# A change to a kernel

A Trainium2 kernel in raw Bass. Each change is traced through the code before it is run; then its result is given, and at the end why.

## The inputs

From the reference program:

~~~python
kernel_name = 'mk_xattn_ffn_d1_seqx_r4_b780c4'
~~~

The reference program's inputs, by name, type and shape:

~~~text
x: float32 [1, 2048, 256]
ctx_1024: float32 [1, 1601, 256]
L0_xattn_Wq: float32 [256, 256]
L0_xattn_bq: float32 [256]
L0_xattn_Wk: float32 [256, 256]
L0_xattn_bk: float32 [256]
L0_xattn_Wv: float32 [256, 256]
L0_xattn_bv: float32 [256]
L0_xattn_Wo: float32 [256, 256]
L0_xattn_bo: float32 [256]
L0_ffn_w1: float32 [1024, 256]
L0_ffn_b1: float32 [1024]
L0_ffn_w2: float32 [256, 1024]
L0_ffn_b2: float32 [256]
~~~

## The kernel

This version passes the check below. Parts that the changes do not touch are left out, as marked.

~~~python
from contextlib import ExitStack
import numpy as np
import concourse.bass as bass
from concourse import mybir
F32 = mybir.dt.float32
BF16 = mybir.dt.bfloat16
F32R = mybir.dt.float32r
ALU = mybir.AluOpType
ACT = mybir.ActivationFunctionType
AX = mybir.AxisListType
P = 128
D = 256
DC = D // P
T = 2048
S = 1601
F = 1024
FB = F // P
BANK = 512
# ... lines 19 to 21 left out
PAIRS = TILES // 2
SB = -(-S // P)
S_LAST = S - (SB - 1) * P
SC = -(-S // BANK)
S_EVEN = S + S % 2
WIDTH = S // SC - S // SC % 2
CHUNKS = [(c * WIDTH, WIDTH if c < SC - 1 else S - c * WIDTH) for c in range(SC)]
QUADS = [(g, min(g + 4, SB)) for g in range(0, SB, 4)]
NT = len(QUADS)
DV = D + 1
SCALE = float(D) ** -0.5
EPS = 1e-5
LOWEST = -3.4028234e38
MAGIC = 12582912.0
# ... lines 36 to 42 stand in the diff
LAST_ROUND = PAIRS + 2
class Count:
    def __init__(self, per_round):
        self.per_round, self.before, self.loop = per_round, 0, None
    def next(self):
        n = self.before
        self.before += 1
        return n if self.loop is None else (self.loop - LOOP[0]) * self.per_round + n
# ... lines 51 to 55 left out
        self.before = self.entry + self.per_round * (LOOP[1] - LOOP[0])
def rounds(engine, do_round, counts=()):
# ... lines 58 to 67 left out
def build(nc, x, ctx, Wq, bq, Wk, bk, Wv, bv, Wo, bo, w1, b1, w2, b2, out):
    x_rows = x.rearrange("a t d -> (a t) d")
    out_rows = out.rearrange("a t d -> (a t) d")
    ctx_rows = ctx.rearrange("a s d -> (a s) d")
    with ExitStack() as stack:
        def sb(name, shape, dt=F32):
            return stack.enter_context(nc.sbuf_tensor(name, shape, dt))
        def sem(name):
            return stack.enter_context(nc.semaphore(name))
        score = [stack.enter_context(nc.psum_tensor(f"score{c}", [P, BANK], F32)) for c in range(SC)]
        turn = [stack.enter_context(nc.psum_tensor(f"turn{c}", [P, BANK], F32)) for c in range(2)]
        result = [stack.enter_context(nc.psum_tensor(f"result{c}", [P, BANK], F32)) for c in range(2)]
        prep = turn + result
        with ExitStack() as early:
            def early_sb(name, shape, dt=F32):
                return early.enter_context(nc.sbuf_tensor(name, shape, dt))
            w1_sb = early_sb("w1_sb", [P, FB, D])
            w2_sb = early_sb("w2_sb", [P, DC, F])
            W_rows = {n: early_sb(f"w_{n}", [P, DC, D]) for n in "qkvo"}
            ctx_high = early_sb("ctx_high", [P, DC, S_EVEN], F32R)
        y2 = sb("y2", [P, 2, F])
        g_usual = sb("g", [P, 2, F])
        g_last = sb("g_last", [P, 2, F])
        y1, o_sb, x2_kept, x2b = (sb(n, [P, 2, D]) for n in ("y1", "o_sb", "x2_kept", "x2b"))
        y2T = sb("y2T", [P, FB, 2 * P], BF16)
# ... lines 93 to 100 stand in the diff
        w2T = sb("w2T", [P, FB, D], BF16)
        bq_col, bk_col, bv_col = (sb(n, [P, DC]) for n in ("bq_col", "bk_col", "bv_col"))
        bo_bc = sb("bo_bc", [P, D])
        bvo_bc = sb("bvo_bc", [P, D])
        b1_bc = sb("b1_bc", [P, F])
        b2_bc = sb("b2_bc", [P, D])
        ident = sb("ident", [P, P])
        ones = sb("ones", [P, P])
        wsum = sb("wsum", [P, 2])
        wmean = sb("wmean", [P, 2])
        winv = sb("winv", [P, 2])
        minus_half = sb("minus_half", [P, 2])
        minus_one = sb("minus_one", [P, 2])
        magic_col = sb("magic_col", [P, 1])
# ... lines 115 to 130 stand in the diff
        s_sb = sb("s_sb", [P, 2, S])
        cand = sb("cand", [P, 2, CAND])
# ... lines 133 to 137 left out
        doubt_row = sb("doubt_row", [P, P])
        doubtful = sb("doubtful", [1, 2], mybir.dt.int32)
# ... lines 140 to 145 stand in the diff
        x_res = sb("x_res", [P, 2, D])
        x2 = sb("x2", [P, 2, D])
# ... lines 148 to 151 left out
        row1 = sb("row1", [P, ROW1, 2])
        g_sq = sb("g_sq", [P, F], BF16)
# ... lines 154 to 200 stand in the diff
        def taken_out(j, u):
            left = PAIRS - 1 - j if isinstance(j, int) else PAIRS
            return j * RESULTS + (7 if left == 0 else 13 if left == 1 else 10) + u
        waits_passed = {"pool": sem("pool_waits_passed"), "dve": sem("dve_waits_passed")}
        def wait_apart(engine, semaphore, value):
            engine.wait_ge(semaphore, value)
            if not isinstance(value, int):
                engine.sem_inc(waits_passed["pool" if engine.engine == nc.gpsimd.engine else "dve"], 1)
        block = stack.enter_context(nc.Block())
        @block.sync
# ... lines 211 to 227 stand in the diff
            sp.dma_start(w2_sb[:, :, :], w2.rearrange("(c p) f -> p c f", p=P)).then_inc(wff_in, 16)
            for u in range(2):
                sp.dma_start(x_res[:, u, :], x_rows[u * P:(u + 1) * P, :]).then_inc(x_res_in[u], 16)
            def load_x(j):
                for u in range(2):
                    sp.wait_ge(xn_ready, j * 2 + u - 1)
                    sp.dma_start(x_in[:, u, :], x_rows[bass.ds((j * 2 + u) * P, P), :]).then_inc(x_in_done, 16)
            def load_residual(t, u):
                sp.wait_ge(x2_step, (t - 2) * X2S + 2)
                sp.dma_start(x_res[:, u, :], x_rows[bass.ds(t * P, P), :]).then_inc(x_res_in[u], 16)
# ... lines 238 to 252 left out
        def _(pool):
# ... lines 254 to 311 left out
            def row_scales_2(j):
# ... lines 313 to 316 left out
                def step(ins):
                    ins.then_inc(row2_step, 1)
# ... lines 319 to 321 left out
                step(pool.tensor_scalar(mean_sq, g_ssq[:, :], 1.0 / F, EPS, ALU.mult, ALU.add))
                step(pool.tensor_tensor(r, mean_sq, minus_half[:, :], ALU.pow))
                step(pool.tensor_tensor(z, r, g_max[:, :], ALU.mult))
                step(pool.tensor_scalar(step_size, z, 1e-5, 1.0 / 127.0, ALU.max, ALU.mult))
                step(pool.tensor_tensor(inverse, step_size, minus_one[:, :], ALU.pow))
# ... lines 327 to 347 stand in the diff
                if 1 <= stage and stage + 1 < PAIRS:
                    split_queries(r + 1)
# ... lines 350 to 356 stand in the diff
                    quantise_1(r - 1)
# ... lines 358 to 370 left out
        def _(act):
            def taken(n, dst, src, **how):
                act.wait_ge(prep_ready, n + 1)
                act.activation(dst, src, ACT.Identity, **how).then_inc(prep_taken, 1)
            def bank(n):
                return prep[n % 4]
            def copy_scores(t, u, c):
# ... lines 378 to 434 stand in the diff
                k = turns.before % 2
                act.wait_ge(turned, turns.next() + 1)
                src = turn[k][0:dst.shape[0], 0:cols]
                if parts > 1:
                    src = src.rearrange("p (b n) -> p b n", b=parts)
                if bias is None:
                    act.activation(dst, src, ACT.Copy).then_inc(turn_taken, 1)
                else:
                    act.activation(dst, src, ACT.Identity, bias=bias).then_inc(turn_taken, 1)
            def take_weights(q):
                lo, hi = QUADS[q]
                rows = P if hi < SB else S_LAST
                take_turn(pT[0:rows, lo * P:hi * P], (hi - lo) * P)
            def do_round(r, stage):
                if 1 <= stage < PAIRS:
                    act.wait_ge(p_ready, r * 2)
# ... lines 451 to 468 stand in the diff
                if stage >= 2:
# ... lines 470 to 472 left out
                    for u in range(2):
# ... lines 474 to 476 left out
                        act.activation(g_sq[:, :], g_of(stage - 2)[:, u, :], ACT.Square,
                                       accum_out=g_ssq[:, u:u + 1]).then_inc(g_sq_ready, 1)
# ... lines 479 to 492 left out
                if stage >= 2:
                    act.wait_ge(row2_step, (r - 1) * ROW2)
                    for u in range(2):
                        act.activation(y2[:, u, :], g_of(stage - 2)[:, u, :], ACT.Identity, scale=row2[:, 5, u:u + 1],
                                       bias=magic_col[:, 0:1]).then_inc(y2_ready, 1)
                    for u in range(2):
                        for h in range(2):
# ... lines 500 to 505 stand in the diff
            def ln1_part_stats(j):
# ... lines 507 to 513 left out
            def candidates(t, u, part=0, parts=1):
                if part == 0:
                    wait_apart(dve, s_copied, (t + 1) * SC)
# ... lines 517 to 623 left out
            def hidden(j):
                dve.wait_ge(row1_step, (j + 1) * ROW1)
                for u in range(2):
                    for h in range(2):
                        bank, _ = take_result()
                        dve.scalar_tensor_tensor(g_of(j)[:, u, h * BANK:(h + 1) * BANK], bank[:, :], row1[:, 6, u:u + 1],
                                                 b1_bc[:, h * BANK:(h + 1) * BANK], ALU.mult,
                                                 ALU.add).then_inc(result_taken, 1)
            def gelu_max(j, u):
                dve.wait_ge(g_ready, j * 2 + u + 1)
                dve.tensor_reduce(g_max[:, u:u + 1], g_of(j)[:, u, :], AX.X, ALU.max,
                                  apply_absolute_value=True).then_inc(g_max_ready, 1)
            def output(j, u):
# ... lines 637 to 640 left out
                dve.scalar_tensor_tensor(o_sb[:, u, :], bank[:, 0:D], row2[:, 6, u:u + 1],
# ... lines 642 to 695 stand in the diff
                    best_8(r * 2, 0, 0)
# ... lines 697 to 767 left out
        def _(pe):
# ... lines 769 to 787 stand in the diff
                for k, (src, at) in enumerate(blocks):
# ... lines 789 to 811 stand in the diff
                if u or not isinstance(t, int) or t > 0:
                    pe.wait_ge(s_copied, (t - 1) * SC + c + 1)
                qs, cols = slice(u * P, (u + 1) * P), slice(at, at + n)
# ... lines 815 to 881 stand in the diff
                    ins = product_of_parts(bank[0:rows, at:at + D],
# ... lines 883 to 896 stand in the diff
                k, first = turns.before % 2, turns.loop is None and turns.before < 2
                n = turns.next()
                if not first:
                    pe.wait_ge(turn_taken, n - 1)
                return turn[k]
            def result_bank():
                k, first = results.before % 2, results.loop is None and results.before < 2
# ... lines 904 to 923 left out
            def turn_y2(u, h):
                bank = turn_bank()
                for k in range(4):
                    ins = pe.transpose(bank[:, k * P:(k + 1) * P], y2[:, u, (h * 4 + k) * P:(h * 4 + k + 1) * P],
                                       ident[:, :])
                ins.then_inc(turned, 1)
            def turn_pair(src):
                bank = turn_bank()
                for c in range(DC):
                    for u in range(2):
# ... lines 934 to 949 stand in the diff
                    for c in range(DC):
                        ins = pe.matmul(bank[:, :], y1T[:, c, u * P:(u + 1) * P],
                                        w1T[:, c, h * BANK:(h + 1) * BANK], start=(c == 0), stop=(c == DC - 1))
                    ins.then_inc(result_ready, 1)
            def do_round(r, stage):
                more, before, late = stage + 1 < PAIRS, 1 <= stage <= PAIRS, stage >= 2
                front = 1 <= stage and more
# ... lines 957 to 990 stand in the diff
                if stage < PAIRS:
                    pe.wait_ge(p_ready, r * 2 + 1)
                    turn_weights(0, 0)
                    landed_0 = turned_so_far()
                    turn_weights(0, 1)
                    landed_1 = turned_so_far()
# ... lines 997 to 1031 left out
                if 1 <= stage < PAIRS:
                    pe.wait_ge(y1_ready, r * 2)
                    turn_pair(y1)
                    y1_landed = turned_so_far()
                if more:
                    scores(r * 2 + 3, 1, 2)
                if 1 <= stage < PAIRS:
                    pe.wait_ge(turn_taken, y1_landed)
                    up(0)
                if more:
# ... lines 1042 to 1047 stand in the diff
def kernel(**inputs):
    from concourse import bacc
# ... lines 1050 to 1060 left out
~~~

## The check

Each version is built for the chip and then run in the instruction-level simulator with its race detector on. The run must end, and the outputs must be finite and agree with the reference within bounds. A version can fail by a data race, a semaphore race, a deadlock, NaN or inf, wrong values, a read of memory that it has not written, or a refusal by the build. The simulator fills memory that was never written with NaN and refuses most reads of bytes that still belong to an earlier tile. The race detector takes semaphore waits and drains, with what follows from them, as order. Queue order serves between TensorE's matmuls and transposes, except in the row-tile case below; on another engine it does not order a compute instruction's write after an earlier compute instruction's read, whatever the distance. It also counts as data races, when nothing orders them, two engines on one PSUM bank and 32-partition quadrant, reads included; two matmuls from different row tiles of one tiling mode into one bank and quadrant; and two Pool instructions in which different Q7 cores both read or both write the same 16 partitions, the cores being counted from each operand's start partition. A wait on an engine's compute instruction covers its earlier compute instructions. Most reads of SBUF or PSUM bytes last written under another tensor's name are refused, padding included.

## Change 1, to the kernel above

~~~diff
--- before.py
+++ after.py
@@ -36,7 +36,9 @@
 PIECE = 50
 PIECES = S // PIECE
 CAND = 8 * PIECES
-TURNS = 1 + 2 + NT + 4 + 1 + NT
+TURNS = 1 + NT + 4 + 1 + NT
+WEIGHT_TURNS = 8
+CTX_PIECE = 4
 RESULTS = 1 + 1 + 2 + 4
 ROW1, ROW2, X2S = 7, 7, 5
 LOOP = (2, PAIRS - 2)
@@ -93,8 +95,11 @@
         y1T = sb("y1T", [P, DC, 2 * P], BF16)
         def g_of(j):
             return g_last if isinstance(j, int) and j == PAIRS - 1 else g_usual
-        WT = {n: sb(f"wt_{n}", [P, DC, D]) for n in "qo"}
-        wk_high, wk_low = (sb(n, [P, DC, D], F32R) for n in ("wk_high", "wk_low"))
+        wo_T = sb("wo_T", [P, DC, D])
+        wq_sum, wq_shift = (sb(n, [P, DC]) for n in ("wq_sum", "wq_shift"))
+        wkq_high, wkq_low = (sb(n, [P, DC, D], F32R) for n in ("wkq_high", "wkq_low"))
+        k_bias = sb("k_bias", [P, DC])
+        abs_spare = sb("abs_spare", [P, FB * D], BF16)
         wvo_high, wvo_low = (sb(n, [P, DC, D], F32R) for n in ("wvo_high", "wvo_low"))
         bv_bc = sb("bv_bc", [P, DC, P])
         w1T = sb("w1T", [P, DC, F], BF16)
@@ -115,16 +120,13 @@
         unmagic_col = sb("unmagic_col", [P, 1])
         ctx_low = sb("ctx_low", [P, DC, S_EVEN], F32R)
         k_high = sb("k_high", [P, DC, S_EVEN], F32R)
-        with nc.sbuf_tensor("ctx_sb", [P, SB, D], F32) as ctx_sb:
-            pass
-        k_low = sb("k_low", [P, SB * D], F32R)[:, 0:DC * S_EVEN].rearrange("p (c s) -> p c s", c=DC)
+        k_low = sb("k_low", [P, DC, S_EVEN], F32R)
         vo = sb("vo", [P, SB, DV])
         x_in = sb("x_in", [P, 2, D])
         ln1_part = sb("ln1_part", [P, 2, 6])
         ln1_mv = sb("ln1_mv", [P, 2, 2])
         ln1_r = sb("ln1_r", [P, 2, 2])
         xn = sb("xn", [P, 2, D])
-        xnT = sb("xnT", [P, DC, 2 * P])
         q_full = sb("q_full", [P, DC, 2 * P])
         q_high = sb("q_high", [P, DC, 2 * P], F32R)
         q_low = sb("q_low", [P, DC, 2 * P], F32R)
@@ -140,6 +142,8 @@
         s_left = sb("s_left", [P, S])
         best_of_all = sb("best_of_all", [P, 8])
         neg_max = sb("neg_max", [P, 2])
+        with nc.sbuf_tensor("ctx_sb", [P, SB, D], F32) as ctx_sb:
+            pass
         e_all = sb("e_all", [P, 2, S])
         pT = sb("pT", [P, SB * P])
         inv_sum = sb("inv_sum", [P, 2])
@@ -154,47 +158,51 @@
         g_ssq = sb("g_ssq", [P, 2])
         g_max = sb("g_max", [P, 2])
         row2 = sb("row2", [P, ROW2, 2])
-        wqk_in, wvo_in, wff_in, bqk_in, bias_in = (sem(n) for n in ("wqk_in", "wvo_in", "wff_in", "bqk_in", "bias_in"))
-        ctx_in = [sem("ctx_in_0"), sem("ctx_in_1")]
+        wq_in, wk_in, wvo_in, bqk_in, bias_in = (sem(n) for n in ("wq_in", "wk_in", "wvo_in", "bqk_in", "bias_in"))
+        wff_in = sem("wff_in")
+        ctx_in = [sem(f"ctx_in_{k}") for k in range(-(-SB // CTX_PIECE))]
         x_in_done, stored = sem("x_in_done"), sem("stored")
         x_res_in = [sem("x_res_in_0"), sem("x_res_in_1")]
         bv_spread, doubt_cleared = sem("bv_spread"), sem("doubt_cleared")
         const_ready, ident_ready = sem("const_ready"), sem("ident_ready")
         prep_ready, prep_taken = sem("prep_ready"), sem("prep_taken")
         wsum_ready, ternary_ready, wscale_step = sem("wsum_ready"), sem("ternary_ready"), sem("wscale_step")
+        ternary_step = sem("ternary_step")
         ln1_step, ln1_row, xn_ready, q_high_ready = sem("ln1_step"), sem("ln1_row"), sem("xn_ready"), sem("q_high_ready")
-        wk_low_ready, ctx_low_ready, wvo_low_ready = sem("wk_low_ready"), sem("ctx_low_ready"), sem("wvo_low_ready")
-        k_low_ready, q_low_ready, first_q_ready = sem("k_low_ready"), sem("q_low_ready"), sem("first_q_ready")
+        wq_step, wkq_low_ready = sem("wq_step"), sem("wkq_low_ready")
+        ctx_low_ready, wvo_low_ready = sem("ctx_low_ready"), sem("wvo_low_ready")
+        k_low_ready, q_low_ready = sem("k_low_ready"), sem("q_low_ready")
         s_ready, s_copied, cand_ready, max_ready = sem("s_ready"), sem("s_copied"), sem("cand_ready"), sem("max_ready")
         topk_step, settle_step, general_step = sem("topk_step"), sem("settle_step"), sem("general_step")
         e_ready, masked, p_ready = sem("e_ready"), sem("masked"), sem("p_ready")
-        turned, turn_taken, xn_turned = sem("turned"), sem("turn_taken"), sem("xn_turned")
+        turned, turn_taken = sem("turned"), sem("turn_taken")
         result_ready, result_taken = sem("result_ready"), sem("result_taken")
         x2_step, xb_ready, bo_ready = sem("x2_step"), sem("xb_ready"), sem("bo_ready")
         row1_step, y1_ready, x2b_ready = sem("row1_step"), sem("y1_ready"), sem("x2b_ready")
         x2_kept_ready = sem("x2_kept_ready")
         g_ready, g_sq_ready, g_max_ready = sem("g_ready"), sem("g_sq_ready"), sem("g_max_ready")
         row2_step, y2_ready = sem("row2_step"), sem("y2_ready")
-        JOB_WQK = 0
-        JOB_CTX = JOB_WQK + 2
         NCTX = -(-SB // 2)
-        JOB_Q0 = JOB_CTX + NCTX
-        JOB_K = JOB_Q0 + 2
-        JOB_MEAN = JOB_K + SC * DC
-        JOB_WO = JOB_MEAN + 1
-        JOB_Q1 = JOB_WO + 1
-        JOB_WVO = JOB_Q1 + 2
-        JOB_BVO = JOB_WVO + 1
-        JOB_VO = JOB_BVO + 1
-        JOB_W1 = JOB_VO + NCTX
-        JOB_W2 = JOB_W1 + 4
-        PREPS = JOB_W2 + 4
+        def ctx_jobs(c):
+            first, last = (0 if k < 0 else -(-(CHUNKS[k][0] + CHUNKS[k][1]) // (2 * P)) for k in (c - 1, c))
+            return range(first, last)
+        JOBS = [("wkq", 0), ("k_bias", 0)]
+        for c in range(SC):
+            JOBS += [("ctx", k) for k in ctx_jobs(c)]
+            if c == 1:
+                JOBS += [("q", 0)]
+            JOBS += [("k", c * DC + o) for o in range(DC)]
+        JOBS += [("wo", 0), ("wvo", 0), ("bvo", 0), ("mean", 0), ("q", 1)] + [("vo", k) for k in range(NCTX)]
+        NUMBER = {job: n for n, job in enumerate(JOBS)}
+        PREPS = len(JOBS)
         def taken_before(n):
-            return n - (n > JOB_Q0 + 1) - (n > JOB_MEAN) - (n > JOB_Q1 + 1)
+            return n - (n > NUMBER["mean", 0])
+        def taken_with(kind, k=0):
+            return taken_before(NUMBER[kind, k] + 1)
         def taken_queries(j):
             if isinstance(j, int) and j == 2:
-                return NT + 3 + DC
-            return NT + (2 * NT + 2 + DC) + (j - 3) * TURNS + 3 + DC
+                return NT + WEIGHT_TURNS + 1
+            return NT + WEIGHT_TURNS + 1 + NT + NT + 1 + (j - 3) * TURNS + 1
         def taken_h(j, u):
             last = isinstance(j, int) and j == PAIRS - 1
             return j * RESULTS + (2 if last else 5) + 2 * u
@@ -211,17 +219,16 @@
         def _(sp):
             def w_load(n, W, s):
                 sp.dma_start(W_rows[n][:, :, :], W.rearrange("(c p) d -> p c d", p=P)).then_inc(s, 16)
-            w_load("k", Wk, wqk_in)
-            w_load("q", Wq, wqk_in)
-            full = SB - 1
-            half = full // 2
-            sp.dma_start(ctx_sb[:, 0:half, :],
-                         ctx_rows[0:half * P, :].rearrange("(b p) d -> p b d", p=P)).then_inc(ctx_in[0], 16)
+            w_load("q", Wq, wq_in)
+            w_load("k", Wk, wk_in)
             for u in range(2):
                 sp.dma_start(x_in[:, u, :], x_rows[u * P:(u + 1) * P, :]).then_inc(x_in_done, 16)
-            sp.dma_start(ctx_sb[:, half:full, :],
-                         ctx_rows[half * P:full * P, :].rearrange("(b p) d -> p b d", p=P)).then_inc(ctx_in[1], 16)
-            sp.dma_start(ctx_sb[0:S_LAST, full, :], ctx_rows[full * P:S, :]).then_inc(ctx_in[1], 16)
+            full = SB - 1
+            for k in range(full // CTX_PIECE):
+                lo, hi = k * CTX_PIECE, (k + 1) * CTX_PIECE
+                sp.dma_start(ctx_sb[:, lo:hi, :],
+                             ctx_rows[lo * P:hi * P, :].rearrange("(b p) d -> p b d", p=P)).then_inc(ctx_in[k], 16)
+            sp.dma_start(ctx_sb[0:S_LAST, full, :], ctx_rows[full * P:S, :]).then_inc(ctx_in[full // CTX_PIECE], 16)
             w_load("v", Wv, wvo_in)
             w_load("o", Wo, wvo_in)
             sp.dma_start(w1_sb[:, :, :], w1.rearrange("(b p) d -> p b d", p=P)).then_inc(wff_in, 16)
@@ -327,21 +334,31 @@
                 step(pool.tensor_tensor(sc, inverse, r, ALU.mult))
                 step(pool.tensor_scalar(dq, step_size, wmean[:, 1:2], None, ALU.mult))
             def split_queries(j):
-                pool.wait_ge(q_high_ready, (j + 1) * DC)
+                pool.wait_ge(q_high_ready, j + 1)
                 if isinstance(j, int) and j <= 1:
-                    pool.wait_ge(first_q_ready, (j + 1) * DC)
+                    pool.wait_ge(prep_taken, taken_with("q", j))
                 else:
                     pool.wait_ge(turn_taken, taken_queries(j))
                 pool.tensor_tensor(q_low[:, :, :], q_full[:, :, :], q_high[:, :, :],
                                    ALU.subtract).then_inc(q_low_ready, 1)
+            def ternary(k, w):
+                pool.tensor_scalar(w[:, :, :], w[:, :, :], winv[:, k:k + 1], MAGIC, ALU.mult,
+                                   ALU.add).then_inc(ternary_step, 1)
+                pool.wait_ge(ternary_step, k + 1)
+                pool.tensor_scalar(w[:, :, :], w[:, :, :], MAGIC + 1.0, MAGIC - 1.0, ALU.min,
+                                   ALU.max).then_inc(ternary_ready, 1)
             normalise(0)
             split_queries(0)
+            pool.wait_ge(bias_in, 4 * 16)
+            for c in range(DC):
+                pool.tensor_scalar(bv_bc[:, c, :], ones[:, :], bv_col[:, c:c + 1], None, ALU.mult).then_inc(bv_spread, 1)
             normalise(1)
+            pool.wait_ge(prep_taken, taken_with("bvo"))
+            pool.tensor_tensor(bo_bc[:, :], bo_bc[:, :], bvo_bc[:, :], ALU.add).then_inc(bo_ready, 1)
             split_queries(1)
             pool.wait_ge(wscale_step, 2)
-            pool.wait_ge(bias_in, 4 * 16)
-            pool.wait_ge(prep_taken, taken_before(JOB_BVO + 1))
-            pool.tensor_tensor(bo_bc[:, :], bo_bc[:, :], bvo_bc[:, :], ALU.add).then_inc(bo_ready, 1)
+            ternary(0, w1_sb)
+            ternary(1, w2_sb)
             pool.wait_ge(bo_ready, 1)
             residual(0, 0)
             def do_round(r, stage):
@@ -350,7 +367,8 @@
                 if stage >= 2:
                     move_residual(r - 2)
                 if stage + 2 < PAIRS:
-                    pool.wait_ge(xn_turned, r + 1)
+                    if stage == 0:
+                        pool.wait_ge(prep_taken, taken_with("q", 1))
                     normalise(r + 2)
                 if stage == PAIRS:
                     row_scales_1(r - 1)
@@ -378,57 +396,74 @@
                 at, n = CHUNKS[c]
                 act.wait_ge(s_ready, t * SC + c + 1)
                 act.activation(s_sb[:, u, at:at + n], score[c][:, 0:n], ACT.Copy).then_inc(s_copied, 1)
-            def take_queries(o, src, taken):
-                act.activation(q_high[:, o, :], src, ACT.Identity, bias=bq_col[:, o:o + 1]).then_inc(q_high_ready, 1)
-                act.activation(q_full[:, o, :], src, ACT.Identity, bias=bq_col[:, o:o + 1]).then_inc(taken, 1)
-            for column, b in ((bk_col, bk), (bq_col, bq)):
+            for column, b in ((bq_col, bq), (bk_col, bk)):
                 act.dma_start(column[:, :], b.rearrange("(c p) -> p c", p=P),
                               allow_slow_non_contiguous=True).then_inc(bqk_in, 16)
             act.wait_ge(const_ready, 6)
-            for k, w in enumerate((wk_high, WT["q"])):
-                taken(JOB_WQK + k, w[:, :, :], bank(JOB_WQK + k)[:, :].rearrange("p (c o) -> p c o", c=DC))
-            for k in range(NCTX):
-                n = min(2 * P, S - 2 * k * P)
-                src = bank(JOB_CTX + k)[:, :].rearrange("p (c s) -> p c s", c=DC)[:, :, 0:n]
-                taken(JOB_CTX + k, ctx_high[:, :, 2 * k * P:2 * k * P + n], src)
-            act.wait_ge(bqk_in, 2 * 16)
-            def take_first(n, j):
-                taken(n, xnT[:, :, :], bank(n)[:, :].rearrange("p (c t) -> p c t", c=DC))
-                act.wait_ge(prep_ready, n + 2)
+            n = NUMBER["wkq", 0]
+            taken(n, wkq_high[:, :, :], bank(n)[:, :].rearrange("p (c o) -> p c o", c=DC))
+            n = NUMBER["k_bias", 0]
+            taken(n, k_bias[:, :], bank(n)[:, 0:DC])
+            def take_context(k):
+                at = 2 * k * P
+                n = min(2 * P, S - at)
+                src = bank(NUMBER["ctx", k])[:, :].rearrange("p (c s) -> p c s", c=DC)[:, :, 0:n]
+                taken(NUMBER["ctx", k], ctx_high[:, :, at:at + n], src)
+            def take_keys(c, o):
+                at, n = CHUNKS[c]
+                job = NUMBER["k", c * DC + o]
+                taken(job, k_high[:, o, at:at + n], bank(job)[:, 0:n], bias=k_bias[:, o:o + 1])
+            def high_queries(src):
+                act.activation(q_high[:, :, :], src, ACT.Identity, bias=ones[:, 0:1]).then_inc(q_high_ready, 1)
+            def full_queries(src, taken):
+                act.activation(q_full[:, :, :], src, ACT.Identity, bias=ones[:, 0:1]).then_inc(taken, 1)
+            def take_first(j):
+                n = NUMBER["q", j]
+                src = bank(n)[:, :].rearrange("p (c t) -> p c t", c=DC)
+                act.wait_ge(prep_ready, n + 1)
                 if j:
                     act.wait_ge(q_low_ready, j)
-                for o in range(DC):
-                    take_queries(o, bank(n + 1)[:, o * 2 * P:(o + 1) * 2 * P], first_q_ready)
+                high_queries(src)
+                full_queries(src, prep_taken)
+            def sum_weights(k, w):
+                act.activation(abs_spare[:, :], w[:, :, :].rearrange("p a b -> p (a b)"), ACT.Abs,
+                               accum_out=wsum[:, k:k + 1]).then_inc(wsum_ready, 1)
             def exp_all(t, u):
                 act.wait_ge(max_ready, t + 1)
                 act.activation(e_all[:, u, :], s_sb[:, u, :], ACT.Exp, bias=neg_max[:, u:u + 1],
                                scale=SCALE).then_inc(e_ready, 1)
-            take_first(JOB_Q0, 0)
-            for k in range(SC * DC):
-                (at, n), o = CHUNKS[k // DC], k % DC
-                taken(JOB_K + k, k_high[:, o, at:at + n], bank(JOB_K + k)[:, 0:n], bias=bk_col[:, o:o + 1])
             for c in range(SC):
-                copy_scores(0, 0, c)
+                for k in ctx_jobs(c):
+                    take_context(k)
+                if c == 0:
+                    act.wait_ge(prep_taken, taken_with("k_bias"))
+                if c == 1:
+                    take_first(0)
+                for o in range(DC):
+                    take_keys(c, o)
+                if c:
+                    copy_scores(0, 0, c - 1)
+            copy_scores(0, 0, SC - 1)
+            act.wait_ge(wff_in, 32)
+            sum_weights(0, w1_sb)
+            act.wait_ge(wsum_ready, 1)
+            sum_weights(1, w2_sb)
+            n = NUMBER["wo", 0]
+            taken(n, wo_T[:, :, :], bank(n)[:, :].rearrange("p (c o) -> p c o", c=DC))
+            n = NUMBER["wvo", 0]
+            taken(n, wvo_high[:, :, :], bank(n)[:, :].rearrange("p (c o) -> p c o", c=DC))
+            n = NUMBER["bvo", 0]
+            taken(n, bvo_bc[:, :], bank(n)[:, 0:D])
             for c in range(SC):
                 copy_scores(1, 1, c)
-            taken(JOB_WO, WT["o"][:, :, :], bank(JOB_WO)[:, :].rearrange("p (c o) -> p c o", c=DC))
-            take_first(JOB_Q1, 1)
-            taken(JOB_WVO, wvo_high[:, :, :], bank(JOB_WVO)[:, :].rearrange("p (c o) -> p c o", c=DC))
-            taken(JOB_BVO, bvo_bc[:, :], bank(JOB_BVO)[:, 0:D])
+            exp_all(0, 0)
+            take_first(1)
             for k in range(NCTX):
-                if k == 1:
-                    exp_all(0, 0)
                 nb = min(2, SB - 2 * k)
                 rows = P if 2 * k + nb < SB else S_LAST
-                taken(JOB_VO + k, vo[0:rows, 2 * k:2 * k + nb, 0:D],
-                      bank(JOB_VO + k)[0:rows, 0:nb * D].rearrange("p (b d) -> p b d", b=nb))
-            for k in range(4):
-                b = k % 2 * 4
-                taken(JOB_W1 + k, w1T[:, k // 2, b * P:(b + 4) * P], bank(JOB_W1 + k)[:, :], bias=unmagic_col[:, 0:1])
-            for k in range(4):
-                c, b = k // 2, k % 2 * 4
-                taken(JOB_W2 + k, w2T[:, b:b + 4, c * P:(c + 1) * P],
-                      bank(JOB_W2 + k)[:, :].rearrange("p (b o) -> p b o", b=4), bias=unmagic_col[:, 0:1])
+                n = NUMBER["vo", k]
+                taken(n, vo[0:rows, 2 * k:2 * k + nb, 0:D],
+                      bank(n)[0:rows, 0:nb * D].rearrange("p (b d) -> p b d", b=nb))
             exp_all(1, 1)
             turns = Count(TURNS)
             def take_turn(dst, cols, parts=1, bias=None):
@@ -451,18 +486,17 @@
                     for c in range(SC):
                         copy_scores(r * 2 + 1, 1, c)
                 if 1 <= stage and stage + 1 < PAIRS:
-                    take_turn(xnT[:, :, :], 2 * D, DC)
+                    k = turns.before % 2
+                    act.wait_ge(turned, turns.next() + 1)
+                    act.wait_ge(q_low_ready, r + 1)
+                    src = turn[k][:, :].rearrange("p (c t) -> p c t", c=DC)
+                    high_queries(src)
+                    full_queries(src, turn_taken)
                 if 1 <= stage <= PAIRS:
                     take_weights(0)
                     take_weights(1)
                 if 1 <= stage < PAIRS:
                     exp_all(r * 2, 0)
-                if 1 <= stage and stage + 1 < PAIRS:
-                    act.wait_ge(q_low_ready, r + 1)
-                    for o in range(DC):
-                        k = turns.before % 2
-                        act.wait_ge(turned, turns.next() + 1)
-                        take_queries(o, turn[k][:, 0:2 * P], turn_taken)
                 if 1 <= stage <= PAIRS:
                     take_weights(2)
                     take_weights(3)
@@ -500,6 +534,13 @@
                             take_turn(y2T[:, h * 4:h * 4 + 4, u * P:(u + 1) * P], BANK, 4, unmagic_col[:, 0:1])
                 if 1 <= stage < PAIRS:
                     take_turn(y1T[:, :, :], 2 * D, DC, unmagic_col[:, 0:1])
+                if stage == 0:
+                    for k in range(4):
+                        b = k % 2 * 4
+                        take_turn(w1T[:, k // 2, b * P:(b + 4) * P], BANK, bias=unmagic_col[:, 0:1])
+                    for k in range(4):
+                        c, b = k // 2, k % 2 * 4
+                        take_turn(w2T[:, b:b + 4, c * P:(c + 1) * P], BANK, 4, unmagic_col[:, 0:1])
             rounds(act, do_round, [turns])
         @block.vector
         def _(dve):
@@ -642,54 +683,56 @@
                                          x2b[:, u, :], ALU.mult, ALU.add).then_inc(result_taken, 1)
             dve.memset(doubt[:, :], 0.0).then_inc(doubt_cleared, 1)
             dve.wait_ge(doubt_cleared, 1)
+            dve.wait_ge(wq_in, 16)
+            dve.tensor_reduce(wq_sum[:, :], W_rows["q"][:, :, :], AX.X, ALU.add).then_inc(wq_step, 1)
+            dve.wait_ge(bqk_in, 2 * 16)
+            dve.wait_ge(wq_step, 1)
+            dve.tensor_tensor(wq_shift[:, :], bq_col[:, :], wq_sum[:, :], ALU.subtract).then_inc(wq_step, 1)
+            dve.wait_ge(wq_step, 2)
+            dve.tensor_scalar(wq_shift[:, :], wq_shift[:, :], 1.0 / D, None, ALU.mult).then_inc(wq_step, 1)
+            dve.wait_ge(wq_step, 3)
+            for o in range(DC):
+                dve.tensor_scalar(W_rows["q"][:, o, :], W_rows["q"][:, o, :], wq_shift[:, o:o + 1], None,
+                                  ALU.add).then_inc(wq_step, 1)
             ln1_part_stats(0)
             ln1_stats(0)
             dve.wait_ge(const_ready, 6)
             for part in (ctx_high, ctx_low):
                 dve.memset(part[:, :, S:S_EVEN].bitcast(F32), 0.0).then_inc(ctx_low_ready, 1)
+            for part in (k_high, k_low):
+                dve.memset(part[:, :, S:S_EVEN].bitcast(F32), 0.0).then_inc(k_low_ready, 1)
             def leave_low(n, low, high, bank, ready):
                 dve.wait_ge(prep_taken, taken_before(n + 1))
                 dve.tensor_tensor(low, bank, high, ALU.subtract).then_inc(ready, 1)
             def two_chunks(n, width=D):
                 return prep[n % 4][:, :].rearrange("p (c o) -> p c o", c=DC)[:, :, 0:width]
-            leave_low(JOB_WQK, wk_low[:, :, :], wk_high[:, :, :], two_chunks(JOB_WQK), wk_low_ready)
-            for k in range(NCTX):
-                at, n = 2 * k * P, min(2 * P, S - 2 * k * P)
-                leave_low(JOB_CTX + k, ctx_low[:, :, at:at + n], ctx_high[:, :, at:at + n],
-                          two_chunks(JOB_CTX + k, n), ctx_low_ready)
-            for part in (k_high, k_low):
-                dve.memset(part[:, :, S:S_EVEN].bitcast(F32), 0.0).then_inc(k_low_ready, 1)
-            dve.wait_ge(bqk_in, 2 * 16)
-            for k in range(SC * DC):
-                (at, n), o = CHUNKS[k // DC], k % DC
-                dve.wait_ge(prep_taken, taken_before(JOB_K + k + 1))
-                dve.scalar_tensor_tensor(k_low[:, o, at:at + n], prep[(JOB_K + k) % 4][:, 0:n], bk_col[:, o:o + 1],
-                                         k_high[:, o, at:at + n], ALU.add, ALU.subtract).then_inc(k_low_ready, 1)
-            dve.wait_ge(bias_in, 4 * 16)
-            for c in range(DC):
-                dve.tensor_scalar(bv_bc[:, c, :], ones[:, :], bv_col[:, c:c + 1], None, ALU.mult).then_inc(bv_spread, 1)
+            n = NUMBER["wkq", 0]
+            leave_low(n, wkq_low[:, :, :], wkq_high[:, :, :], two_chunks(n), wkq_low_ready)
+            dve.wait_ge(prep_taken, taken_with("k_bias"))
+            for c in range(SC):
+                for k in ctx_jobs(c):
+                    at = 2 * k * P
+                    n = min(2 * P, S - at)
+                    leave_low(NUMBER["ctx", k], ctx_low[:, :, at:at + n], ctx_high[:, :, at:at + n],
+                              two_chunks(NUMBER["ctx", k], n), ctx_low_ready)
+                at, n = CHUNKS[c]
+                for o in range(DC):
+                    job = NUMBER["k", c * DC + o]
+                    dve.wait_ge(prep_taken, taken_before(job + 1))
+                    dve.scalar_tensor_tensor(k_low[:, o, at:at + n], prep[job % 4][:, 0:n], k_bias[:, o:o + 1],
+                                             k_high[:, o, at:at + n], ALU.add, ALU.subtract).then_inc(k_low_ready, 1)
             ln1_part_stats(1)
             ln1_stats(1)
-            dve.wait_ge(wff_in, 32)
-            for k, w in enumerate((w1_sb, w2_sb)):
-                dve.tensor_reduce(wsum[:, k:k + 1], w[:, :, :], AX.XY, ALU.add,
-                                  apply_absolute_value=True).then_inc(wsum_ready, 1)
             candidates(0, 0)
             best_8(0, 0, 0)
-            dve.wait_ge(prep_ready, JOB_MEAN + 1)
-            dve.tensor_scalar(wmean[:, :], prep[JOB_MEAN % 4][:, 0:2], 1.0 / (D * F), 1e-5,
+            n = NUMBER["wvo", 0]
+            leave_low(n, wvo_low[:, :, :], wvo_high[:, :, :], two_chunks(n), wvo_low_ready)
+            n = NUMBER["mean", 0]
+            dve.wait_ge(prep_ready, n + 1)
+            dve.tensor_scalar(wmean[:, :], prep[n % 4][:, 0:2], 1.0 / (D * F), 1e-5,
                               ALU.mult, ALU.max).then_inc(wscale_step, 1)
             dve.wait_ge(wscale_step, 1)
             dve.reciprocal(winv[:, :], wmean[:, :]).then_inc(wscale_step, 1)
-            dve.wait_ge(wscale_step, 2)
-            for k, w in enumerate((w1_sb, w2_sb)):
-                dve.tensor_scalar(w[:, :, :], w[:, :, :], winv[:, k:k + 1], MAGIC, ALU.mult,
-                                  ALU.add).then_inc(wscale_step, 1)
-                dve.wait_ge(wscale_step, 3 + k)
-                dve.tensor_scalar(w[:, :, :], w[:, :, :], MAGIC + 1.0, MAGIC - 1.0, ALU.min,
-                                  ALU.max).then_inc(ternary_ready, 1)
-                if k == 0:
-                    leave_low(JOB_WVO, wvo_low[:, :, :], wvo_high[:, :, :], two_chunks(JOB_WVO), wvo_low_ready)
             def do_round(r, stage):
                 attention, x2_now, late = stage < PAIRS, 1 <= stage <= PAIRS, 2 <= stage
                 if 1 <= stage < PAIRS:
@@ -769,19 +812,17 @@
             def prep_bank(n):
                 if n >= 4:
                     pe.wait_ge(prep_taken, taken_before(n - 3))
-                if n - 4 == JOB_WQK:
-                    pe.wait_ge(wk_low_ready, 1)
-                if JOB_CTX <= n - 4 < JOB_Q0:
-                    pe.wait_ge(ctx_low_ready, n - 4 - JOB_CTX + 1 + 2)
-                if n - 4 == JOB_WVO:
-                    pe.wait_ge(wvo_low_ready, 1)
-                if JOB_K <= n - 4 < JOB_MEAN:
-                    pe.wait_ge(k_low_ready, n - 4 - JOB_K + 1 + 2)
-                if n - 4 in (JOB_Q0 + 1, JOB_Q1 + 1):
-                    for q_ready in (q_high_ready, first_q_ready):
-                        pe.wait_ge(q_ready, DC if n - 4 < JOB_Q1 else 2 * DC)
-                if n - 4 == JOB_MEAN:
-                    pe.wait_ge(wscale_step, 1)
+                    kind, k = JOBS[n - 4]
+                    if kind == "wkq":
+                        pe.wait_ge(wkq_low_ready, 1)
+                    if kind == "ctx":
+                        pe.wait_ge(ctx_low_ready, k + 1 + 2)
+                    if kind == "k":
+                        pe.wait_ge(k_low_ready, k + 1 + 2)
+                    if kind == "wvo":
+                        pe.wait_ge(wvo_low_ready, 1)
+                    if kind == "mean":
+                        pe.wait_ge(wscale_step, 1)
                 return prep[n % 4]
             def prep_turn(n, blocks):
                 bank = prep_bank(n)
@@ -789,23 +830,23 @@
                     rows = src.shape[0]
                     ins = pe.transpose(bank[:, at:at + rows], src, ident[0:rows, 0:rows])
                 ins.then_inc(prep_ready, 1)
-            def weights_T(n, name):
-                prep_turn(n, [(W_rows[name][:, o, c * P:(c + 1) * P], c * D + o * P)
-                              for c in range(DC) for o in range(DC)])
             def product_of_parts(out, factors):
                 steps = [(a, b) for ah, al, bh, bl in factors for a, b in ((al, bh), (ah, bl), (ah, bh))]
                 for i, (a, b) in enumerate(steps):
                     ins = pe.matmul(out, a, b, start=(i == 0), stop=(i == len(steps) - 1))
                 return ins
-            def project_keys():
-                for k in range(SC * DC):
-                    (at, n), o = CHUNKS[k // DC], k % DC
-                    n += n % 2
-                    ws, cols = slice(o * P, (o + 1) * P), slice(at, at + n)
-                    bank = prep_bank(JOB_K + k)
+            def project_keys(c):
+                at, n = CHUNKS[c]
+                n += n % 2
+                cols = slice(at, at + n)
+                for o in range(DC):
+                    ws = slice(o * P, (o + 1) * P)
+                    bank = prep_bank(NUMBER["k", c * DC + o])
+                    pe.wait_ge(wkq_low_ready, 1)
+                    pe.wait_ge(ctx_low_ready, ctx_jobs(c).stop + 2)
                     product_of_parts(
-                        bank[:, 0:n], [(wk_high[:, c, ws], wk_low[:, c, ws], ctx_high[:, c, cols], ctx_low[:, c, cols])
-                                       for c in range(DC)]).then_inc(prep_ready, 1)
+                        bank[:, 0:n], [(wkq_high[:, j, ws], wkq_low[:, j, ws], ctx_high[:, j, cols], ctx_low[:, j, cols])
+                                       for j in range(DC)]).then_inc(prep_ready, 1)
             def scores(t, u, c):
                 at, n = CHUNKS[c]
                 n += n % 2
@@ -815,67 +856,72 @@
                 product_of_parts(
                     score[c][:, 0:n], [(q_high[:, k, qs], q_low[:, k, qs], k_high[:, k, cols], k_low[:, k, cols])
                                        for k in range(DC)]).then_inc(s_ready, 1)
-            pe.wait_ge(ident_ready, 2)
-            pe.wait_ge(wqk_in, 32)
-            weights_T(JOB_WQK, "k")
-            weights_T(JOB_WQK + 1, "q")
-            for k in range(NCTX):
-                if k == 0:
-                    pe.wait_ge(ctx_in[0], 16)
-                if k == (SB - 1) // 2 // 2:
-                    pe.wait_ge(ctx_in[1], 32)
+            def turn_context(k):
+                pe.wait_ge(ctx_in[2 * k // CTX_PIECE], 16)
                 blocks = []
                 for b in range(2 * k, min(2 * k + 2, SB)):
                     rows = P if b < SB - 1 else S_LAST
                     blocks += [(ctx_sb[0:rows, b, c * P:(c + 1) * P], c * D + (b - 2 * k) * P) for c in range(DC)]
-                prep_turn(JOB_CTX + k, blocks)
-            def first_queries(n, j):
+                prep_turn(NUMBER["ctx", k], blocks)
+            def first_queries(j):
                 pe.wait_ge(xn_ready, (j + 1) * 2)
-                prep_turn(n, [(xn[:, u, c * P:(c + 1) * P], c * D + u * P) for c in range(DC) for u in range(2)])
-                bank = prep_bank(n + 1)
-                pe.wait_ge(prep_taken, taken_before(n + 1))
-                if j:
-                    pe.sem_inc(xn_turned, 1)
+                prep_turn(NUMBER["q", j], [(xn[:, u, c * P:(c + 1) * P], c * D + u * P)
+                                           for c in range(DC) for u in range(2)])
+            pe.wait_ge(ident_ready, 2)
+            pe.wait_ge(wk_in, 16)
+            pe.wait_ge(wq_step, 3 + DC)
+            bank = prep_bank(NUMBER["wkq", 0])
+            for j in range(DC):
                 for o in range(DC):
-                    for c in range(DC):
-                        ins = pe.matmul(bank[:, o * 2 * P:(o + 1) * 2 * P], WT["q"][:, c, o * P:(o + 1) * P],
-                                        xnT[:, c, :], start=(c == 0), stop=(c == DC - 1))
-                ins.then_inc(prep_ready, 1)
-            first_queries(JOB_Q0, 0)
-            pe.wait_ge(ctx_low_ready, NCTX + 2)
-            project_keys()
-            pe.wait_ge(q_low_ready, 1)
+                    ins = pe.matmul(bank[:, j * D:(j + 1) * D], W_rows["k"][:, o, j * P:(j + 1) * P], W_rows["q"][:, o, :],
+                                    start=(o == 0), stop=(o == DC - 1))
+            ins.then_inc(prep_ready, 1)
+            bank = prep_bank(NUMBER["k_bias", 0])
+            pe.wait_ge(bqk_in, 2 * 16)
+            for j in range(DC):
+                for o in range(DC):
+                    ins = pe.matmul(bank[:, j:j + 1], W_rows["q"][:, o, j * P:(j + 1) * P], bk_col[:, o:o + 1],
+                                    start=(o == 0), stop=(o == DC - 1))
+            ins.then_inc(prep_ready, 1)
+            for c in range(SC):
+                for k in ctx_jobs(c):
+                    turn_context(k)
+                if c == 1:
+                    first_queries(0)
+                project_keys(c)
+                if c == 1:
+                    pe.wait_ge(q_high_ready, 1)
+                    pe.wait_ge(q_low_ready, 1)
+                if c:
+                    pe.wait_ge(k_low_ready, c * DC + 2)
+                    scores(0, 0, c - 1)
             pe.wait_ge(k_low_ready, SC * DC + 2)
-            for c in range(SC):
-                scores(0, 0, c)
+            scores(0, 0, SC - 1)
+            pe.wait_ge(wvo_in, 32)
+            prep_turn(NUMBER["wo", 0], [(W_rows["o"][:, o, c * P:(c + 1) * P], c * D + o * P)
+                                        for c in range(DC) for o in range(DC)])
+            pe.wait_ge(prep_taken, taken_with("wo"))
+            bank = prep_bank(NUMBER["wvo", 0])
+            for i in range(DC):
+                for c in range(DC):
+                    ins = pe.matmul(bank[:, i * D:(i + 1) * D], W_rows["v"][:, c, i * P:(i + 1) * P], wo_T[:, c, :],
+                                    start=(c == 0), stop=(c == DC - 1))
+            ins.then_inc(prep_ready, 1)
+            bank = prep_bank(NUMBER["bvo", 0])
+            pe.wait_ge(bv_spread, DC)
+            for c in range(DC):
+                ins = pe.matmul(bank[:, 0:D], bv_bc[:, c, :], wo_T[:, c, :], start=(c == 0), stop=(c == DC - 1))
+            ins.then_inc(prep_ready, 1)
             pe.wait_ge(wsum_ready, 2)
             pe.wait_ge(const_ready, 6)
-            pe.matmul(prep_bank(JOB_MEAN)[:, 0:2], ones[:, :], wsum[:, :], start=True, stop=True).then_inc(prep_ready, 1)
+            pe.matmul(prep_bank(NUMBER["mean", 0])[:, 0:2], ones[:, :], wsum[:, :], start=True,
+                      stop=True).then_inc(prep_ready, 1)
             for c in range(SC):
                 scores(1, 1, c)
-            pe.wait_ge(wvo_in, 32)
-            weights_T(JOB_WO, "o")
-            first_queries(JOB_Q1, 1)
-            pe.wait_ge(prep_taken, taken_before(JOB_WO + 1))
-            bank = prep_bank(JOB_WVO)
-            for i in range(DC):
-                for c in range(DC):
-                    ins = pe.matmul(bank[:, i * D:(i + 1) * D], W_rows["v"][:, c, i * P:(i + 1) * P], WT["o"][:, c, :],
-                                    start=(c == 0), stop=(c == DC - 1))
-            ins.then_inc(prep_ready, 1)
-            bank = prep_bank(JOB_BVO)
-            pe.wait_ge(bv_spread, DC)
-            for c in range(DC):
-                ins = pe.matmul(bank[:, 0:D], bv_bc[:, c, :], WT["o"][:, c, :], start=(c == 0), stop=(c == DC - 1))
-            ins.then_inc(prep_ready, 1)
-            pe.wait_ge(q_high_ready, 2 * DC)
-            pe.wait_ge(q_low_ready, 2)
-            for c in range(SC):
-                scores(2, 0, c)
-            pe.wait_ge(prep_taken, taken_before(JOB_WVO + 1))
+            first_queries(1)
             pe.wait_ge(wvo_low_ready, 1)
             for k in range(NCTX):
-                bank = prep_bank(JOB_VO + k)
+                bank = prep_bank(NUMBER["vo", k])
                 for b in range(2 * k, min(2 * k + 2, SB)):
                     rows = min(P, S_EVEN - b * P)
                     at, cols = (b - 2 * k) * D, slice(b * P, b * P + rows)
@@ -883,14 +929,10 @@
                                 [(ctx_high[:, c, cols], ctx_low[:, c, cols], wvo_high[:, c, :], wvo_low[:, c, :])
                                  for c in range(DC)])
                 ins.then_inc(prep_ready, 1)
-            pe.wait_ge(ternary_ready, 1)
-            for k in range(4):
-                c, b = k // 2, k % 2 * 4
-                prep_turn(JOB_W1 + k, [(w1_sb[:, b + i, c * P:(c + 1) * P], i * P) for i in range(4)])
-            pe.wait_ge(ternary_ready, 2)
-            for k in range(4):
-                c, b = k // 2, k % 2 * 4
-                prep_turn(JOB_W2 + k, [(w2_sb[:, c, (b + i) * P:(b + i + 1) * P], i * P) for i in range(4)])
+            pe.wait_ge(q_high_ready, 2)
+            pe.wait_ge(q_low_ready, 2)
+            for c in range(SC):
+                scores(2, 0, c)
             pe.wait_ge(prep_taken, taken_before(PREPS))
             turns, results = Count(TURNS), Count(RESULTS)
             def turn_bank():
@@ -934,16 +976,14 @@
                         ins = pe.transpose(bank[:, c * D + u * P:c * D + (u + 1) * P], src[:, u, c * P:(c + 1) * P],
                                            ident[:, :])
                 ins.then_inc(turned, 1)
+            def turn_rows(blocks):
+                bank = turn_bank()
+                for i, src in enumerate(blocks):
+                    ins = pe.transpose(bank[:, i * P:(i + 1) * P], src, ident[:, :])
+                ins.then_inc(turned, 1)
             def turned_so_far():
                 n = turns.before
                 return n if turns.loop is None else (turns.loop - LOOP[0]) * TURNS + n
-            def queries(o, xn_landed):
-                bank = turn_bank()
-                pe.wait_ge(turn_taken, xn_landed)
-                for c in range(DC):
-                    ins = pe.matmul(bank[:, 0:2 * P], WT["q"][:, c, o * P:(o + 1) * P], xnT[:, c, :],
-                                    start=(c == 0), stop=(c == DC - 1))
-                ins.then_inc(turned, 1)
             def up(u):
                 for h in range(2):
                     bank = result_bank()
@@ -957,34 +997,23 @@
                 if front:
                     pe.wait_ge(xn_ready, (r + 2) * 2)
                     turn_pair(xn)
-                    xn_landed = turned_so_far()
                 if before:
                     pe.wait_ge(p_ready, r * 2)
                     turn_weights(1, 0)
                     landed_0 = turned_so_far()
                     turn_weights(1, 1)
                     landed_1 = turned_so_far()
-                if front:
-                    queries(0, xn_landed)
-                if before:
                     bank = result_bank()
                     weighted(bank, 0, landed_0)
-                if front:
-                    queries(1, xn_landed)
-                    pe.sem_inc(xn_turned, 1)
-                    pe.wait_ge(q_high_ready, (r + 1) * DC + 1)
-                if before:
                     turn_weights(1, 2)
                     landed_2 = turned_so_far()
                     weighted(bank, 1, landed_1)
-                if front:
-                    pe.wait_ge(q_high_ready, (r + 2) * DC)
-                if before:
                     turn_weights(1, 3)
                     landed_3 = turned_so_far()
                     weighted(bank, 2, landed_2)
                     weighted(bank, 3, landed_3).then_inc(result_ready, 1)
                 if front:
+                    pe.wait_ge(q_high_ready, r + 2)
                     pe.wait_ge(q_low_ready, r + 2)
                     for c in range(SC):
                         scores(r * 2 + 2, 0, c)
@@ -1042,6 +1071,13 @@
                     scores(r * 2 + 3, 1, 3)
                 if 1 <= stage < PAIRS:
                     up(1)
+                if stage == 0:
+                    pe.wait_ge(ternary_ready, 1)
+                    for k in range(4):
+                        turn_rows([w1_sb[:, k % 2 * 4 + i, k // 2 * P:(k // 2 + 1) * P] for i in range(4)])
+                    pe.wait_ge(ternary_ready, 2)
+                    for k in range(4):
+                        turn_rows([w2_sb[:, k // 2, (k % 2 * 4 + i) * P:(k % 2 * 4 + i + 1) * P] for i in range(4)])
             rounds(pe, do_round, [turns, results])
 _INS = ["x", "ctx_1024", "L0_xattn_Wq", "L0_xattn_bq", "L0_xattn_Wk", "L0_xattn_bk", "L0_xattn_Wv", "L0_xattn_bv",
         "L0_xattn_Wo", "L0_xattn_bo", "L0_ffn_w1", "L0_ffn_b1", "L0_ffn_w2", "L0_ffn_b2"]
~~~

### Trace

Step 1. The hunks in order.
- Constants: `TURNS` loses 2, and `WEIGHT_TURNS = 8` and `CTX_PIECE = 4` are new.
- Buffers: `WT`, `wk_*` and `xnT` go. `wo_T`, `wq_sum`, `wq_shift`, `wkq_*`, `k_bias` and `abs_spare` come. `k_low` gets its own shape, and `ctx_sb` moves onto the bytes of `e_all`.
- - Semaphores and `JOBS`: a job list replaces the constants; `taken_with` is new and `taken_queries` gives new counts.
- SP: order and pieces of the loads.
- Pool: `split_queries` counts, `bv_bc`, `ternary`, and a `prep_taken` wait before `normalise`.
- ACT: chunked preparation, weight sums, queries taken once, weight turns in round 0.
- DVE: folds the bias into `W_rows["q"]`; drops the sums and ternary work.
- PE: `wkq` and `k_bias` products, interleaved keys and scores, weight turns in round 0.

Step 2. Is the folded algebra right? Each row of Wq gains s = (bq − ΣW)/D, and queries become xn + 1. The product is W·xn + ΣW + s·Σxn + s·D. With Σxn = 0 after normalisation this is W·xn + bq. The old path used `xnT` directly with `bq_col`, so no further affine term is hidden between. Keys become W'ᵀ(Wk·ctx + bk), which matches `wkq` plus `k_bias`. For `wkq`, lhsT is `W_rows["k"][:, o, j*P:...]` and rhs is `W_rows["q"][:, o, :]`: context dim on partitions, xn dim on columns, as `wkq_high[:, j, ws]` is used. Each start/stop group closes before the next one clears the bank's bits, so the two groups per bank are sound.

Step 3. The DVE chain on `W_rows["q"]`: reduce (`wq_step` 1), subtract after 1, scale after 2, two adds after 3. PE waits `3 + DC` = 5. The reduce's read is covered before the in-place write. `bqk_in` 32 covers both columns for DVE and PE.

Step 4. Job numbers. `CHUNKS` are 400, 400, 400, 401; context jobs per chunk are {0,1}, {2,3}, {4}, {5,6}. The list is wkq 0, k_bias 1, ctx 2-3, k 4-5, ctx 6-7, q0 8, k 9-10, ctx 11, k 12-13, ctx 14-15, k 16-17, wo 18, wvo 19, bvo 20, mean 21, q1 22, vo 23-29. `PREPS` = 30. ACT takes in exactly this order except mean, so `taken_before` is exact.

Step 5. Can PE overwrite a bank still being read? `prep_bank(4)` waits 1 taken and `wkq_low_ready`. `prep_bank(8)` examines job 4, a key, and waits `k_low_ready` 3 (two memsets plus one). `prep_bank(21)` examines job 17 and waits 10. `prep_bank(23)` waits `wvo_low_ready`; `prep_bank(25)` waits `wscale_step` 1. DVE reads follow ACT's read through `prep_taken`, so no two engines share the bank. The handover waits 29 taken, which closes the loop's unguarded first turns.

Step 6. Early scores. For c = 1, `scores(0, 0, 0)` needs keys up to 400: `k_low_ready` 4 is both memsets and k0, k1. The last chunk waits 10. Keys for chunk 0 wait `ctx_low_ready` 4, covering columns 0-511. In chunk 3, column 1601 is the early memset.

Step 7. Context pieces: blocks 0-3, 4-7, 8-11 and 12 on four semaphores. `2 * k // 4` gives 0,0,1,1,2,2,3; each holds one DMA, full at 16.

Step 8. Aliasing. `ctx_sb` is 13 × 1024 = 13312 bytes; `e_all` is 12808, so 504 bytes lie beyond `e_all`, reaching into `pT`. ACT's first `e_all` write follows its takes of all context jobs, hence PE's last read. `pT`'s overlapped columns lie in quad 0, written for all 128 partitions first. Of the early tensors, `w1_sb` lies under `y2` and `w2_sb` under `g`. Both now live through round 0. `hidden(0)` waits for results of `up`, issued by PE after the weight turns, and a wait on that covers the transposes. `y2` comes later still. `ctx_high` lies under `y1`, `x2_kept` and others, whose first values depend on stage 1.

Step 9. Space: −2048 for the two weight copies made one, +4096 for `abs_spare`, −496 for `k_low`, −2048 for `xnT`, plus three tiny columns. The total shrinks.

Step 10. Query reuse. `take_first(1)` waits `prep_ready` 23; PE issued those transposes after `scores(1, 1, c)`, so `q_high` is free. `q_low_ready` 1 protects `q_full`. In the loop ACT waits `turned` for xn, issued after pair r's scores, and `q_low_ready` r+1. Pool then waits `q_high_ready` j+1 and the taken count.

Step 11. Turn counts. Round 0 has 4 + 8. Round 1 has 1 + 4 + 4 + 1. So `taken_queries(2)` = 13, and for j = 3 it is 4+8+1+4+4+1+1 = 23: 12, then 10, then the xn turn. Middle rounds have 1+4+4+1+4 = 14 = `TURNS`, even, so bank parity repeats. For j = PAIRS−1 only full rounds lie between. In round 0 both PE and ACT put the eight weight turns last, in the same block order.

Step 12. xn reuse. `normalise(1)` follows `prep_taken` 9; `normalise(2)` follows 22; later ones follow `split_queries(r + 1)` in the same round, whose turn wait covers the transposes. Removing `xn_turned` leaves no gap.

Step 13. Pool's new work. `bv_bc` reads `ones`; `prep_taken` 9 comes after ACT's `const_ready` 6, so those bytes are ready. `ternary` is ordered by `ternary_step` k+1, and `wscale_step` 2 lies after both ACT sums by way of the mean. The two `abs_spare` writes are separated by `wsum_ready` 1. ACT's `accum_out` goes to fp32 while the spare is bf16, the form that `g_sq` has.

Step 14. Could ACT's earlier `exp_all(0, 0)` deadlock? It waits `max_ready` 1 before `take_first(1)`, on which Pool's `split_queries(1)`, PE's vo jobs and Pool's round 0 depend. DVE before its rounds needs wvo taken and the mean, both given before that point. Scores of tile 0 were copied earlier. The lines raising `max_ready` are left out; a dependence of them on Pool's round 0 would close a cycle, but the printed Pool pieces show none. PE's bvo wait on `bv_spread` is met before `normalise(1)`.

Step 15. Round 0's end: PE waits `ternary_ready`, given by Pool before `residual(0, 0)`. ACT's copies of tile 2 must precede its weight turns; the weight turns stand last in its round. `up(0)` in stage 1 waits `y1_landed`, which includes all w1T and w2T takes.

Step 16. Weighing. No fault follows from the printed lines. Remaining risks are the unseen `max_ready` chain and rounding near selection ties. The riskiest new access is DVE's write of `g` over `w2_sb` after the late transposes; the `result_ready` increment on `up`, issued behind `turn_rows`, closes it. The forecast is that the version passes.

Verdict before the run: it passes the check (chance of passing: 80 in 100).

### Result

The version passed the check. It also gave the right result on a Trainium2 chip.

## Why change 1 passed

A near version failed with a data race:

~~~text
RaceCondition: Single-core race (core 0)
WRITE(ctx_sb) without proper synchronization with prior op WRITE(vo) which is Pool instruction #13, but this WRITE is only synchronized with Pool instructions through #4. The current op is SDMA packets on HWDGE queue of SP (qSPDynamicHW) engines 0,1,2,3,4,5,6,7,8,9,10,11,12,13,14,15 (#4 on engine 0).
Prior Instruction I-210 :  PL Memset out=[dt.float32@vo_set+256:[[3341, 128], [257, 13]]] mode=Const constant=1065353216  update:S[const_ready]++1
[cut]
~~~

From that version to this one:

~~~diff
--- before.py
+++ after.py
@@ -122,6 +122,4 @@
         k_high = sb("k_high", [P, DC, S_EVEN], F32R)
         k_low = sb("k_low", [P, DC, S_EVEN], F32R)
-        with nc.sbuf_tensor("ctx_sb", [P, SB, D], F32) as ctx_sb:
-            pass
         vo = sb("vo", [P, SB, DV])
         x_in = sb("x_in", [P, 2, D])
@@ -145,4 +143,6 @@
         best_of_all = sb("best_of_all", [P, 8])
         neg_max = sb("neg_max", [P, 2])
+        with nc.sbuf_tensor("ctx_sb", [P, SB, D], F32) as ctx_sb:
+            pass
         e_all = sb("e_all", [P, 2, S])
         pT = sb("pT", [P, SB * P])
~~~

The easiest place to break is the scratch placement of `ctx_sb`. SP issues its `ctx_sb` loads with no wait, so nothing may write those bytes beforehand. Here the block stands just before `e_all = sb("e_all", [P, 2, S])`. The first printed write to `e_all` is ACT's `exp_all(0, 0)`, after ACT has taken all seven context jobs. Each take waits `prep_ready`, and so follows PE's reads of `ctx_sb`. The 504 bytes beyond `e_all`, reaching into `pT` if the two are packed without padding, are written later still.

In the near version the same block stood before `vo = sb("vo", [P, SB, DV])`. The message names the pair: the SP queue's write of `ctx_sb` and Pool's I-210, a memset of the ones column at `vo_set+256`, step 257, count 13. With one base for both, 12 of the 13 columns fall inside the 3328 elements of `ctx_sb`. The write was synchronised with Pool only through #4, while the memset is #13.

The deciding rule comes from the message and the check: two writes to the same bytes, one by an engine's instruction and one by a DMA that another engine issues, need a wait between them. Before the change, `ctx_sb` shared its bytes with `k_low`, which no constant memset touched early. The near version's effect on a chip was not run.

The trace in hindsight. The forecast was right. Step 8 decided it: it placed `ctx_sb` (13312 bytes) over `e_all` (12808) and ordered the first `e_all` write behind the context takes. It did not ask which neighbouring buffers receive an early memset, which is the near version's fault, and step 16 ranked `g` over `w2_sb` as riskier.

Recounted: 30 jobs, 29 taken, `taken_queries` 13 and 23, 14 turns in a middle round, and context pieces 0,0,1,1,2,2,3.

Step 14 rested on left-out lines for `max_ready`; step 12 relied on the unprinted body of `normalise`. The result settles step 14's possible cycle and the doubt about rounding near selection ties for the tested inputs.

To carry over. When a scratch buffer filled by unwaited DMAs is moved onto the bytes of a later buffer, list every early writer of the new host buffer, constant memsets on other engines included, and find the wait that orders each against the load.
